# ScalarE activation-table preloading around the rotary sine/cosine step of each chunk

A Trainium2 kernel in raw Bass, reviewed for correctness before it was run.

## The reference

~~~python
import numpy as np
import jax
import jax.numpy as jnp
def _softmax(x, axis=-1):
    return jax.nn.softmax(x, axis=axis)
def _gelu(x):
    return jax.nn.gelu(x, approximate=True)
def _silu(x):
    return jax.nn.silu(x)
def _sigmoid(x):
    return jax.nn.sigmoid(x)
def _layernorm(x, axis=-1, eps=1e-05):
    m = jnp.mean(x, axis=axis, keepdims=True)
    v = jnp.var(x, axis=axis, keepdims=True)
    return (x - m) / jnp.sqrt(v + eps)
def _scatter_add(tgt, idx, src, axis=0):
    return tgt.at[idx].add(src)
def _segment_sum(src, seg, n):
    return jax.ops.segment_sum(src, seg, n)
kernel_name = 'mk_adaln_attn_ffn_d1_seqx_r8_2afba5'
def setup_inputs(seed: int=0):
    np.random.seed(seed)
    _w = jnp.asarray
    def _rec_inputs():
        import jax
        import jax.numpy as jnp
        _rk = jax.random.key(seed)
        x = -0.0003929 + 0.9999 * jax.random.normal(jax.random.fold_in(_rk, 1), (64, 32, 512), jnp.float32)
        _lenS = 32 - jax.random.randint(jax.random.fold_in(_rk, 7), (64,), 0, max(1, 32 // 4) + 1, jnp.int32)
        _lenS2 = 32 - jax.random.randint(jax.random.fold_in(_rk, 8), (64,), 0, max(1, 32 // 4) + 1, jnp.int32)
        pos_BxS = jnp.broadcast_to(jnp.arange(32, dtype=jnp.int32), (64, 32))
        itok_B_0_7 = jax.random.randint(jax.random.fold_in(_rk, 13), (64,), 0, 8, jnp.int32)
        _validS = jnp.arange(32)[None, :] < _lenS[:, None]
        _validS2 = jnp.arange(32)[None, :] < _lenS2[:, None]
        _causal = jnp.tril(jnp.ones((32, 32), dtype=bool))
        mask_BxS_bf1 = jnp.ones((64, 32), dtype=bool)
        return (x, pos_BxS, itok_B_0_7, mask_BxS_bf1)
    x, pos_BxS, itok_B_0_7, mask_BxS_bf1 = _rec_inputs()
    def _L0_cond_setup():
        import jax, jax.numpy as jnp
        import numpy as np
        H, HKV, D, HID = (32, 8, 128, 512)
        THETA = 500000.0
        NAD, R = (8, 16)
        BATCH, T = (4, 128)
        def apply_rope(x, positions, head_dim, theta):
            half = head_dim // 2
            freq = theta ** (-jnp.arange(half, dtype=jnp.float32) / half)
            ang = positions.astype(jnp.float32)[..., None] * freq
            cos = jnp.cos(ang)[:, :, None, :]
            sin = jnp.sin(ang)[:, :, None, :]
            x1, x2 = jnp.split(x, 2, axis=-1)
            out = jnp.concatenate([x1 * cos - x2 * sin, x2 * cos + x1 * sin], axis=-1)
            return out.astype(x.dtype)
        def lora_linear(x, w, a, b, adapter_indices):
            base = jnp.einsum('bti,io->bto', x, w)
            ax = jnp.einsum('bti,bir->btr', x, a[adapter_indices])
            return base + jnp.einsum('btr,bro->bto', ax, b[adapter_indices])
        key = jax.random.key(seed)
        ks = jax.random.split(key, 16)
        s = 0.02
        inp = {'x': jax.random.normal(ks[0], (BATCH, T, HID), jnp.float32), 'attention_mask': jnp.ones((BATCH, T), bool), 'positions': jnp.tile(jnp.arange(T, dtype=jnp.int32)[None, :], (BATCH, 1)), 'adapter_indices': jax.random.randint(ks[1], (BATCH,), 0, NAD, jnp.int32), 'wq': jax.random.normal(ks[2], (HID, H * D), jnp.float32) * s, 'wk': jax.random.normal(ks[3], (HID, HKV * D), jnp.float32) * s, 'wv': jax.random.normal(ks[4], (HID, HKV * D), jnp.float32) * s, 'wo': jax.random.normal(ks[5], (H * D, HID), jnp.float32) * s, 'aq': jax.random.normal(ks[6], (NAD, HID, R), jnp.float32) * 0.01, 'bq': jax.random.normal(ks[7], (NAD, R, H * D), jnp.float32) * 0.01, 'ak': jax.random.normal(ks[8], (NAD, HID, R), jnp.float32) * 0.01, 'bk': jax.random.normal(ks[9], (NAD, R, HKV * D), jnp.float32) * 0.01, 'av': jax.random.normal(ks[10], (NAD, HID, R), jnp.float32) * 0.01, 'bv': jax.random.normal(ks[11], (NAD, R, HKV * D), jnp.float32) * 0.01, 'ao': jax.random.normal(ks[12], (NAD, H * D, R), jnp.float32) * 0.01, 'bo': jax.random.normal(ks[13], (NAD, R, HID), jnp.float32) * 0.01}
        return inp
    _L0_cond_all = _L0_cond_setup()
    _L0_cond_in = {k: v for k, v in _L0_cond_all.items() if k in ('wq', 'wk', 'wv', 'wo', 'aq', 'bq', 'ak', 'bk', 'av', 'bv', 'ao', 'bo')}
    del _L0_cond_all
    def _L0_attn_setup():
        import jax, jax.numpy as jnp
        import numpy as np
        HIDDEN = 512
        HEADS = 32
        D_K = HIDDEN // HEADS
        key = jax.random.key(seed)
        ks = jax.random.split(key, 5)
        scale = 1.0 / np.sqrt(HIDDEN)
        x = jax.random.normal(ks[0], (2, 256, HIDDEN), dtype=jnp.float32)
        w_q = jax.random.uniform(ks[1], (HIDDEN, HIDDEN), jnp.float32, -scale, scale)
        w_k = jax.random.uniform(ks[2], (HIDDEN, HIDDEN), jnp.float32, -scale, scale)
        w_v = jax.random.uniform(ks[3], (HIDDEN, HIDDEN), jnp.float32, -scale, scale)
        w_o = jax.random.uniform(ks[4], (HIDDEN, HIDDEN), jnp.float32, -scale, scale)
        return {'x': x, 'w_q': w_q, 'w_k': w_k, 'w_v': w_v, 'w_o': w_o}
    _L0_attn_all = _L0_attn_setup()
    _L0_attn_in = {k: v for k, v in _L0_attn_all.items() if k in ('w_q', 'w_k', 'w_v', 'w_o')}
    del _L0_attn_all
    def _L0_cond2_setup():
        import jax, jax.numpy as jnp
        import numpy as np
        TOP_K = 2
        LANG_BIAS = 5.0
        SCALING = 32.0 / 16.0
        LANGUAGE_PAD_ID = -1
        key = jax.random.key(seed)
        ks = jax.random.split(key, 6)
        B, T, D, O, E, R = (4, 256, 512, 512, 8, 16)
        x = jax.random.normal(ks[0], (B, T, D), dtype=jnp.float32)
        language_ids = jax.random.randint(ks[1], (B,), 0, E).astype(jnp.int64)
        W = jax.random.normal(ks[2], (O, D), dtype=jnp.float32) * (1.0 / np.sqrt(D))
        Wr = jax.random.normal(ks[3], (E, D), dtype=jnp.float32) * (1.0 / np.sqrt(D))
        A = jax.random.normal(ks[4], (E, R, D), dtype=jnp.float32) * (1.0 / np.sqrt(D))
        Bm = jax.random.normal(ks[5], (O, R), dtype=jnp.float32) * 0.0
        Bm = jnp.broadcast_to(Bm, (E, O, R)) + jax.random.normal(ks[5], (E, O, R), dtype=jnp.float32) * 0.02
        return {'x': x, 'language_ids': language_ids, 'W': W, 'Wr': Wr, 'A': A, 'B': Bm}
    _L0_cond2_all = _L0_cond2_setup()
    _L0_cond2_in = {k: v for k, v in _L0_cond2_all.items() if k in ('W', 'Wr', 'A', 'B')}
    del _L0_cond2_all
    def _L0_ffn_setup():
        import jax, jax.numpy as jnp
        import numpy as np
        D_IN = 512
        D_OUT = 512
        RANK = 16
        NUM_EXPERTS = 8
        TOP_K = 2
        SCALING = 32.0 / RANK
        key = jax.random.key(seed)
        ks = jax.random.split(key, 6)
        x = jax.random.normal(ks[0], (4, 256, D_IN), dtype=jnp.float32)
        W_base = jax.random.normal(ks[1], (D_OUT, D_IN), dtype=jnp.float32) * (1.0 / np.sqrt(D_IN))
        b_base = jax.random.normal(ks[2], (D_OUT,), dtype=jnp.float32) * 0.01
        W_router = jax.random.normal(ks[3], (NUM_EXPERTS, D_IN), dtype=jnp.float32) * 0.01
        A_stack = jax.random.uniform(ks[4], (NUM_EXPERTS, RANK, D_IN), dtype=jnp.float32, minval=-1.0, maxval=1.0) * (1.0 / np.sqrt(D_IN))
        B_stack = jax.random.normal(ks[5], (NUM_EXPERTS, D_OUT, RANK), dtype=jnp.float32) * 0.02
        return {'x': x, 'W_base': W_base, 'b_base': b_base, 'W_router': W_router, 'A_stack': A_stack, 'B_stack': B_stack}
    _L0_ffn_all = _L0_ffn_setup()
    _L0_ffn_in = {k: v for k, v in _L0_ffn_all.items() if k in ('W_base', 'b_base', 'W_router', 'A_stack', 'B_stack')}
    del _L0_ffn_all
    return {'x': x, 'pos_BxS': pos_BxS, 'itok_B_0_7': itok_B_0_7, 'mask_BxS_bf1': mask_BxS_bf1, 'L0_cond_wq': _L0_cond_in['wq'], 'L0_cond_wk': _L0_cond_in['wk'], 'L0_cond_wv': _L0_cond_in['wv'], 'L0_cond_wo': _L0_cond_in['wo'], 'L0_cond_aq': _L0_cond_in['aq'], 'L0_cond_bq': _L0_cond_in['bq'], 'L0_cond_ak': _L0_cond_in['ak'], 'L0_cond_bk': _L0_cond_in['bk'], 'L0_cond_av': _L0_cond_in['av'], 'L0_cond_bv': _L0_cond_in['bv'], 'L0_cond_ao': _L0_cond_in['ao'], 'L0_cond_bo': _L0_cond_in['bo'], 'L0_attn_w_q': _L0_attn_in['w_q'], 'L0_attn_w_k': _L0_attn_in['w_k'], 'L0_attn_w_v': _L0_attn_in['w_v'], 'L0_attn_w_o': _L0_attn_in['w_o'], 'L0_cond2_W': _L0_cond2_in['W'], 'L0_cond2_Wr': _L0_cond2_in['Wr'], 'L0_cond2_A': _L0_cond2_in['A'], 'L0_cond2_B': _L0_cond2_in['B'], 'L0_ffn_W_base': _L0_ffn_in['W_base'], 'L0_ffn_b_base': _L0_ffn_in['b_base'], 'L0_ffn_W_router': _L0_ffn_in['W_router'], 'L0_ffn_A_stack': _L0_ffn_in['A_stack'], 'L0_ffn_B_stack': _L0_ffn_in['B_stack']}
def reference(x, pos_BxS, itok_B_0_7, mask_BxS_bf1, L0_cond_wq, L0_cond_wk, L0_cond_wv, L0_cond_wo, L0_cond_aq, L0_cond_bq, L0_cond_ak, L0_cond_bk, L0_cond_av, L0_cond_bv, L0_cond_ao, L0_cond_bo, L0_attn_w_q, L0_attn_w_k, L0_attn_w_v, L0_attn_w_o, L0_cond2_W, L0_cond2_Wr, L0_cond2_A, L0_cond2_B, L0_ffn_W_base, L0_ffn_b_base, L0_ffn_W_router, L0_ffn_A_stack, L0_ffn_B_stack):
    import jax
    import jax.numpy as jnp
    def _L0_cond_ref(x, attention_mask, positions, adapter_indices, wq, wk, wv, wo, aq, bq, ak, bk, av, bv, ao, bo):
        import jax, jax.numpy as jnp
        import numpy as np
        H, HKV, D, HID = (32, 8, 128, 512)
        THETA = 500000.0
        NAD, R = (8, 16)
        BATCH, T = (4, 128)
        def apply_rope(x, positions, head_dim, theta):
            half = head_dim // 2
            freq = theta ** (-jnp.arange(half, dtype=jnp.float32) / half)
            ang = positions.astype(jnp.float32)[..., None] * freq
            cos = jnp.cos(ang)[:, :, None, :]
            sin = jnp.sin(ang)[:, :, None, :]
            x1, x2 = jnp.split(x, 2, axis=-1)
            out = jnp.concatenate([x1 * cos - x2 * sin, x2 * cos + x1 * sin], axis=-1)
            return out.astype(x.dtype)
        def lora_linear(x, w, a, b, adapter_indices):
            base = jnp.einsum('bti,io->bto', x, w)
            ax = jnp.einsum('bti,bir->btr', x, a[adapter_indices])
            return base + jnp.einsum('btr,bro->bto', ax, b[adapter_indices])
        B, Tt, _ = x.shape
        G = H // HKV
        q = lora_linear(x, wq, aq, bq, adapter_indices).reshape(B, Tt, H, D)
        k = lora_linear(x, wk, ak, bk, adapter_indices).reshape(B, Tt, HKV, D)
        v = lora_linear(x, wv, av, bv, adapter_indices).reshape(B, Tt, HKV, D)
        q = apply_rope(q, positions, D, THETA)
        k = apply_rope(k, positions, D, THETA)
        qg = q.reshape(B, Tt, HKV, G, D)
        scale = 1.0 / np.sqrt(D)
        logits = jnp.einsum('bqhgd,bkhd->bhgqk', qg, k) * scale
        causal = jnp.tril(jnp.ones((Tt, Tt), bool))
        mask = causal[None, None, None] & attention_mask[:, None, None, None, :]
        logits = jnp.where(mask, logits, jnp.finfo(logits.dtype).min)
        p = jax.nn.softmax(logits, axis=-1)
        o = jnp.einsum('bhgqk,bkhd->bqhgd', p, v).reshape(B, Tt, H * D)
        return lora_linear(o, wo, ao, bo, adapter_indices)
    def _L0_attn_ref(x, w_q, w_k, w_v, w_o):
        import jax, jax.numpy as jnp
        import numpy as np
        HIDDEN = 512
        HEADS = 32
        D_K = HIDDEN // HEADS
        B, S, _ = x.shape
        def proj(w):
            y = jnp.einsum('bsd,ed->bse', x, w)
            return y.reshape(B, S, HEADS, D_K).transpose(0, 2, 1, 3)
        q, k, v = (proj(w_q), proj(w_k), proj(w_v))
        scores = jnp.einsum('bhqd,bhkd->bhqk', q, k) / jnp.sqrt(jnp.float32(D_K))
        attn = jax.nn.softmax(scores, axis=-1)
        out = jnp.einsum('bhqk,bhkd->bhqd', attn, v)
        out = out.transpose(0, 2, 1, 3).reshape(B, S, HIDDEN)
        return jnp.einsum('bse,oe->bso', out, w_o)
    def _L0_cond2_ref(x, language_ids, W, Wr, A, B):
        import jax, jax.numpy as jnp
        import numpy as np
        TOP_K = 2
        LANG_BIAS = 5.0
        SCALING = 32.0 / 16.0
        LANGUAGE_PAD_ID = -1
        base = jnp.einsum('btd,od->bto', x, W)
        E = Wr.shape[0]
        logits = jnp.einsum('btd,ed->bte', x.astype(jnp.float32), Wr.astype(jnp.float32))
        expert_targets = language_ids
        valid = expert_targets >= 0
        tgt = jnp.where(valid, expert_targets, 0)
        bias = jax.nn.one_hot(tgt, E, dtype=logits.dtype) * LANG_BIAS
        bias = jnp.where(valid[:, None], bias, 0.0)
        logits = logits + bias[:, None, :]
        topw, topi = jax.lax.top_k(logits, TOP_K)
        weights = jax.nn.softmax(topw, axis=-1)
        gates = jnp.sum(jax.nn.one_hot(topi, E, dtype=weights.dtype) * weights[..., None], axis=-2)
        gates = gates.astype(x.dtype)
        h = jnp.einsum('btd,erd->bter', x, A)
        lora_out = jnp.einsum('bter,bte,eor->bto', h, gates, B)
        return base + SCALING * lora_out
    def _L0_ffn_ref(x, W_base, b_base, W_router, A_stack, B_stack):
        import jax, jax.numpy as jnp
        import numpy as np
        D_IN = 512
        D_OUT = 512
        RANK = 16
        NUM_EXPERTS = 8
        TOP_K = 2
        SCALING = 32.0 / RANK
        orig_shape = x.shape
        xf = x.reshape(-1, D_IN)
        logits = xf @ W_router.T
        probs = jax.nn.softmax(logits, axis=-1)
        topk_p, topk_i = jax.lax.top_k(probs, TOP_K)
        topk_p = topk_p / jnp.sum(topk_p, axis=-1, keepdims=True)
        combine = jnp.sum(jax.nn.one_hot(topk_i, NUM_EXPERTS, dtype=xf.dtype) * topk_p[..., None], axis=1)
        h = jnp.einsum('nd,erd->ner', xf, A_stack)
        h = h * combine[..., None]
        lora_out = jnp.einsum('ner,eor->no', h, B_stack) * SCALING
        base_out = xf @ W_base.T + b_base
        out = base_out + lora_out
        return out.reshape(orig_shape[:-1] + (D_OUT,))
    x = x + _L0_attn_ref(_L0_cond_ref(x, mask_BxS_bf1, pos_BxS, itok_B_0_7, L0_cond_wq, L0_cond_wk, L0_cond_wv, L0_cond_wo, L0_cond_aq, L0_cond_bq, L0_cond_ak, L0_cond_bk, L0_cond_av, L0_cond_bv, L0_cond_ao, L0_cond_bo), L0_attn_w_q, L0_attn_w_k, L0_attn_w_v, L0_attn_w_o)
    x = x + _L0_ffn_ref(_L0_cond2_ref(x, itok_B_0_7, L0_cond2_W, L0_cond2_Wr, L0_cond2_A, L0_cond2_B), L0_ffn_W_base, L0_ffn_b_base, L0_ffn_W_router, L0_ffn_A_stack, L0_ffn_B_stack)
    return x
_drawn_inputs = setup_inputs
def setup_inputs(seed=0):
    import zlib
    import numpy as np
    out = dict(_drawn_inputs(seed))
    spreads = {}
    factors = {'L0_cond_wq': 8.0,
     'L0_cond_wk': 8.0,
     'L0_cond_aq': 8.0,
     'L0_cond_bq': 8.0,
     'L0_cond_ak': 8.0,
     'L0_cond_bk': 8.0,
     'L0_cond_av': 8.0,
     'L0_cond_bv': 8.0,
     'L0_cond_ao': 8.0,
     'L0_cond_bo': 8.0,
     'L0_attn_w_q': 8.0,
     'L0_attn_w_k': 8.0,
     'L0_cond2_Wr': 5.096,
     'L0_ffn_b_base': 8.0}
    for name, (base, spread) in spreads.items():
        noise = np.random.default_rng([zlib.crc32(name.encode()), seed]).standard_normal(out[name].shape)
        drawn = base * np.exp(spread * noise) if base else spread * noise
        out[name] = jnp.asarray(drawn.astype(out[name].dtype))
    for name, factor in factors.items():
        out[name] = (out[name] * factor).astype(out[name].dtype)
    return out
~~~

## The kernel before

This version passed the check below.

Parts that the change does not touch are left out, as marked.

~~~python
from contextlib import ExitStack
import numpy as np
import concourse.bass as bass
from concourse import mybir
ALU = mybir.AluOpType
ACT = mybir.ActivationFunctionType
AX = mybir.AxisListType
F32 = mybir.dt.float32
F32R = mybir.dt.float32r
I32 = mybir.dt.int32
U8 = mybir.dt.uint8
B, T, DM = 64, 32, 512
TOKENS = B * T
P = 128
CT = 512
CHUNKS = TOKENS // CT
TILES = CT // P
KC = DM // P
KVH, GROUP, HD = 8, 4, 128
E, R = 8, 16
HEADS2, HD2 = 32, 16
THETA = 500000.0
LANG_BIAS, SCALING = 5.0, 2.0
FLT_MAX = 3.4028234663852886e38
PIECE = 5 * P
SLOTS = 11
RAWS = 3
PRIMED = 1
CONTENTS = [13, 13, 13, 10, 10, 10, 9, 9, 10, 10, 11]
SLOT_BASE = [sum(CONTENTS[:s]) for s in range(SLOTS)]
LORA_A_SLOTS = [8, 9, 10]
WO_FIRST = {6: 0, 7: 0, 8: 1, 9: 1, 10: 1}
QKV2_FIRST = 8
OUT2_PIECES = [(3, 8), (4, 8), (5, 8), (7, 8)]
BO_PIECE = (10, 9)
ROUTED = [
# ... lines 37 to 39 left out
HEAD_ORDER = [8, 9, 0, 1, 10, 2, 3, 4, 5]
STEP_ORDER = [0, 1, 2, 3, 4, 5, 10, 6, 7, 8, 9]
EPI_ORDER = [10, 6, 7, 8, 9]
MID_PIECES = [(3, 9), (4, 9), (5, 9), (10, 10)]
def _per_raw(n):
    return [len(range(r, n, RAWS)) for r in range(RAWS)]
RAW_HEAD, RAW_STEP, RAW_EPI, RAW_B, RAW_MID = map(_per_raw, (9, SLOTS, 5, 3, 4))
RAW_CHUNK = [8 * s + e + 4 * b + m + h
             for s, e, b, m, h in zip(RAW_STEP, RAW_EPI, RAW_B, RAW_MID, RAW_HEAD)]
def raw_use(c, part, j, k=0):
    r = j % RAWS
    before = j // RAWS
    if part == "prologue":
        return r, before
    n = before + RAW_HEAD[r] + c * RAW_CHUNK[r]
    if part == "step":
        return r, n + k * RAW_STEP[r]
    n = n + KVH * RAW_STEP[r]
    if part == "epi":
        return r, n
    n = n + RAW_EPI[r]
    if part == "b":
        return r, n + k * RAW_B[r]
    n = n + KC * RAW_B[r]
    if part == "mid":
        return r, n
    return r, n + RAW_MID[r]
PROJ = {"k": (0, 0), "v": (1, 0), "q0": (2, 0), "q1": (3, 0), "q2": (0, 1), "q3": (1, 1), "vT": (2, 1)}
WOUT = {"ho": (3, 0), "y0": (0, 0), "y1": (1, 0), "y2": (2, 0), "y3": (3, 1)}
N_LORA, N_PROJ, N_WO, N_ROUTE = [1, 1, 1, 0], [2, 2, 2, 1], [1, 1, 1, 2], [1, 1, 1, 1]
RING_CHUNK = [a + KVH * (b + w) + KC + 1 + 2 * r
              for a, b, w, r in zip(N_LORA, N_PROJ, N_WO, N_ROUTE)]
def ring_use(c, part, which, k=0):
    if part == "proj":
        b, at = PROJ[which]
        done = 0 if isinstance(k, int) and k == 0 else k - 1
        n = k * N_PROJ[b] + done * N_WO[b] + at + N_LORA[b]
    elif part == "wo":
        b, at = WOUT[which]
        n = (KVH if isinstance(k, int) and k == KVH else k + 1) * N_PROJ[b] + (k - 1) * N_WO[b] + at + N_LORA[b]
    elif part == "lora":
        b, n = which, 0
    else:
        b = which
        n = N_LORA[b] + KVH * (N_PROJ[b] + N_WO[b])
        if part == "b":
            n = n + k
        else:
            n = n + KC
            if part == "route":
                n = n + 1 + k * N_ROUTE[b]
    return b, n + c * RING_CHUNK[b]
C_FREQ, C_SIGN, C_EID, C_EVEN, C_ODD = range(5)
C_HM = 5
C_TIE = 13
C_E = 21
C_CAUSAL = 29
C_IDENT = 61
C_COLS = C_IDENT + P
def constants():
    p = np.arange(P)
    half = HD // 2
    c = np.zeros((P, C_COLS), np.float32)
    freq = np.float32(THETA) ** (-np.arange(half, dtype=np.float32) / np.float32(half))
    c[:, C_FREQ] = freq[p % half]
    c[:, C_SIGN] = np.where(p < half, -1.0, 1.0)
    c[:, C_EID] = p // R
    c[:, C_EVEN] = (p // HD2) % 2 == 0
    c[:, C_ODD] = (p // HD2) % 2 == 1
    c[:, C_HM:C_HM + 8] = (p // HD2)[:, None] == np.arange(8)
    c[:, C_TIE:C_TIE + 8] = 8 - np.arange(8)
    c[:, C_E:C_E + 8] = np.arange(8)
    c[:, C_CAUSAL:C_CAUSAL + T] = (p % T)[:, None] >= np.arange(T)
    c[:, C_IDENT:] = np.eye(P)
    return c
TWO_PI = 2 * np.pi
ROUND = 1.5 * 2.0 ** 23
PI_A = 6.28125
PI_B = float(np.float32(np.float32((TWO_PI - PI_A) * 2 ** 20).astype(np.int64) / 2 ** 20))
PI_C = float(np.float32(TWO_PI - PI_A - PI_B))
PI_IN = 3.1415925
N_TABLE = 11
N_ROUTING = 17
class Chain:
    def __init__(self, eng, sem, base):
        self.eng, self.sem, self.base, self.n = eng, sem, base, 0
    def then(self, ins):
        ins.then_inc(self.sem, 1)
        self.n += 1
        self.eng.wait_ge(self.sem, self.base + self.n)
def build(nc, xT, pos, idx, idx_tile, mask, bias, consts, stream, outT):
    with ExitStack() as ctx:
        def sb(name, shape, dt=F32):
            return ctx.enter_context(nc.sbuf_tensor(name, shape, dt))
        def sem(name):
            return ctx.enter_context(nc.semaphore(name))
        w_hi_t = [sb(f"w_hi{s}", [P, PIECE], F32R) for s in range(SLOTS)]
        w_lo_t = [sb(f"w_lo{s}", [P, PIECE], F32R) for s in range(SLOTS)]
        raw = [sb(f"raw{r}", [P, PIECE]) for r in range(RAWS)]
        act_hi = [sb(f"act_hi{i}", [P, KC, CT], F32R) for i in range(2)]
        act_lo = [sb(f"act_lo{i}", [P, KC, CT], F32R) for i in range(2)]
        q_hi, q_lo = sb("q_hi", [P, GROUP, CT], F32R), sb("q_lo", [P, GROUP, CT], F32R)
        k_hi, k_lo = sb("k_hi", [P, CT], F32R), sb("k_lo", [P, CT], F32R)
        v_hi, v_lo = sb("v_hi", [P, TILES, P], F32R), sb("v_lo", [P, TILES, P], F32R)
        p_hi, p_lo = sb("p_hi", [P, TILES * GROUP, 4, T], F32R), sb("p_lo", [P, TILES * GROUP, 4, T], F32R)
        o_hi, o_lo = sb("o_hi", [P, GROUP, CT], F32R), sb("o_lo", [P, GROUP, CT], F32R)
        h_hi, h_lo = sb("h_hi", [P, 3, CT], F32R), sb("h_lo", [P, 3, CT], F32R)
        x_res = sb("x_res", [P, KC, CT])
        y_acc = sb("y_acc", [P, KC + 1, CT])
        cos_t, sin_t = sb("cos_t", [P, CT]), sb("sin_t", [P, CT])
        own = sb("own", [P, CT])
        r_cos, r_sin = sb("r_cos", [P, 2, CT]), sb("r_sin", [P, 2, CT])
        roped = r_cos
        q2_hi, q2_lo = r_cos[:, 0, :], r_cos[:, 1, :]
        odd_f, o2_f = r_sin[:, 0, :], r_sin[:, 1, :]
        x_next = [r_cos[:, 0, :], r_cos[:, 1, :], r_sin[:, 0, :], r_sin[:, 1, :]]
        h_f = sb("h_f", [P, 2, CT])
        v_f = h_f[:, 0, :]
        sT = sb("sT", [P, TILES * GROUP, T])
        sc = sb("sc", [P, TILES * GROUP, T])
        pT = sb("pT", [P, TILES * GROUP, T])
        pos_i = pT[:, :, :].rearrange("p a b -> p (a b)").bitcast(I32)
        idx_i = sc[:, :, :].rearrange("p a b -> p (a b)").bitcast(I32)
        s_max, s_sum, s_inv = (sb(n, [P, TILES * GROUP]) for n in ("s_max", "s_sum", "s_inv"))
        mask_u = sb("mask_u", [P, TILES, T], U8)
        mask_f = sb("mask_f", [P, TILES, T])
        cst = sb("cst", [P, C_COLS])
        ffn_b = sb("ffn_b", [P, KC])
        idx_ti = sb("idx_ti", [P, TILES], I32)
        idx_tf = sb("idx_tf", [P, TILES])
        lang = sb("lang", [P, TILES, E])
        rt = {n: sb("rt_" + n, [P, TILES, E]) for n in ("l", "eq", "one", "l2", "two", "gate")}
        rs = {n: sb("rs_" + n, [P, TILES]) for n in ("m1", "m2", "c", "d", "e", "s", "w1", "w2")}
        gate_x, gate_t = sT[:, :, :].rearrange("p a (e r) -> p (a e) r", e=2)\
            .rearrange("p (a e) r -> p a e r", a=TILES), pT[:, :, :].rearrange("p a b -> p (a b)")
        ring = [ctx.enter_context(nc.psum_tensor(f"ring{b}", [P, CT], F32)) for b in range(4)]
        att = ctx.enter_context(nc.psum_tensor("att", [P, TILES, CT], F32))
        ring_full = [sem(f"ring_full{b}") for b in range(4)]
        ring_free = [sem(f"ring_free{b}") for b in range(4)]
        raw_full = [sem(f"raw_full{r}") for r in range(RAWS)]
        raw_free = [sem(f"raw_free{r}") for r in range(RAWS)]
        w_hi_ok = [sem(f"w_hi_ok{s}") for s in range(SLOTS)]
        w_ok = [sem(f"w_ok{s}") for s in range(SLOTS)]
        ld_const, ld_x, ld_pos, ld_idx = (sem(n) for n in ("ld_const", "ld_x", "ld_pos", "ld_idx"))
        ld_mask, ld_tile, ld_res, stored = (sem(n) for n in ("ld_mask", "ld_tile", "ld_res", "stored"))
        act_hi_ok = [sem(f"act_hi_ok{i}") for i in range(2)]
        act_ok = [[sem(f"act_ok{i}{a}") for a in range(KC)] for i in range(2)]
        own_ok, y_zero, table, masking, zeroed, trig_ok = (sem(n) for n in ("own_ok", "y_zero", "table", "masking", "zeroed", "trig_ok"))
        h_f_ok, h_hi_ok, h_ok = (sem(n) for n in ("h_f_ok", "h_hi_ok", "h_ok"))
        rope_part, rope_sum, qk_hi_ok, qk_ok = (sem(n) for n in ("rope_part", "rope_sum", "qk_hi_ok", "qk_ok"))
        v_hi_ok, s_full, s_evac, smax, exp_ok = (sem(n) for n in ("v_hi_ok", "s_full", "s_evac", "smax", "exp_ok"))
        p_hi_ok, p_ok, pv_full, o_hi_ok, o_ok = (sem(n) for n in ("p_hi_ok", "p_ok", "pv_full", "o_hi_ok", "o_ok"))
        q2_hi_ok, k2_hi_ok, qx_ok = (sem(n) for n in ("q2_hi_ok", "k2_hi_ok", "qx_ok"))
        pv2_full, odd_ok, o2_ok, o2_hi_ok, o2_lo_ok = (sem(n) for n in ("pv2_full", "odd_ok", "o2_ok", "o2_hi_ok", "o2_lo_ok"))
        routing, gating, route_exp, gate_ok, base_full, f_sum = (sem(n) for n in ("routing", "gating", "route_exp", "gate_ok", "base_full", "f_sum"))
        ident = cst[:, C_IDENT:C_IDENT + P]
        QK = {"k": 0, "q0": 1, "q1": 2, "q2": 3, "q3": 4}
        def f(ap):
            return ap.bitcast(F32)
        def w_count(c, s, content):
            return c * CONTENTS[s] + (content + 1)
        def step_of(c, k):
            return c * KVH + k
        def soft(c, group):
            return c * 16 + group
        block = ctx.enter_context(nc.Block())
        @block.sync
        def _(sp):
            def load(c, part, j, slot, content, k=0):
                r, n = raw_use(c, part, j, k)
                sp.wait_ge(raw_free[r], n + PRIMED)
                src = stream[bass.ds(content + SLOT_BASE[slot], 1)].rearrange("o p n -> (o p) n")
                sp.dma_start(raw[r][:, :], src).then_inc(raw_full[r], 16)
            def load_head(c, part, pieces=range(len(HEAD_ORDER))):
                for j in pieces:
                    load(c, part, j, HEAD_ORDER[j], 0)
            sp.dma_start(cst[:, :], consts).then_inc(ld_const, 16)
            sp.dma_start(ffn_b[:, :], bias).then_inc(ld_const, 16)
            def chunk_of(dram, c):
                return dram[bass.ds(c, 1)].rearrange("o p n -> (o p) n")
            def load_next(c):
                for a in range(KC):
                    sp.dma_start(x_next[a], chunk_of(xT, c)[:, a * CT:(a + 1) * CT]).then_inc(ld_x, 16)
                sp.dma_start(idx_i, chunk_of(idx, c)).then_inc(ld_idx, 16)
                sp.dma_start(mask_u[:, :, :].rearrange("p a t -> p (a t)"), chunk_of(mask, c)).then_inc(ld_mask, 16)
                sp.dma_start(idx_ti[:, :], chunk_of(idx_tile, c)).then_inc(ld_tile, 16)
            sp.sem_inc(stored, 16 * PRIMED)
            load_next(0)
            sp.dma_start(pos_i, chunk_of(pos, 0)).then_inc(ld_pos, 16)
            load_head(0, "prologue")
            with sp.Fori(0, CHUNKS) as c:
                sp.wait_ge(f_sum, c * KC + PRIMED)
                sp.dma_start(x_res[:, :, :].rearrange("p a t -> p (a t)"), chunk_of(xT, c)).then_inc(ld_res, 16)
                def step(k):
                    for j, s in enumerate(STEP_ORDER):
                        load(c, "step", j, s, k + WO_FIRST[s] if s in WO_FIRST else k + 1, k)
                step(0)
                with sp.Fori(1, KVH) as k:
                    step(k)
                for j, s in enumerate(EPI_ORDER):
                    load(c, "epi", j, s, KVH + WO_FIRST[s])
                with sp.Fori(0, KC) as hb:
                    for s in range(3):
                        load(c, "b", s, s, hb + QKV2_FIRST + 1, hb)
                for j, (s, content) in enumerate(MID_PIECES):
                    load(c, "mid", j, s, content)
                for a in range(KC):
                    sp.wait_ge(act_ok[0][a], c * 2 + 2)
                load_next(c + 1)
                load_head(c, "head", range(6))
                sp.wait_ge(h_f_ok, c * 6 + 6)
                sp.dma_start(pos_i, chunk_of(pos, c + 1)).then_inc(ld_pos, 16)
                load_head(c, "head", range(6, len(HEAD_ORDER)))
                sp.wait_ge(f_sum, c * KC + KC + PRIMED)
                sp.dma_start(outT[bass.ds(c, 1)].rearrange("o p n -> (o p) n"),
                             y_acc[:, 0:KC, :].rearrange("p a t -> p (a t)")).then_inc(stored, 16)
            sp.wait_ge(stored, 16 * (CHUNKS + PRIMED))
        @block.tensor
        def _(pe):
            def three(out, w, x, start, stop):
                nc.tensor.matmul(out, w[0], x[0], start=start, stop=False)
                nc.tensor.matmul(out, w[1], x[0], start=False, stop=False)
                return nc.tensor.matmul(out, w[0], x[1], start=False, stop=stop)
            def w(s, a, n=P):
                return w_hi_t[s][:, a:a + n], w_lo_t[s][:, a:a + n]
            def open_bank(use):
                b, n = use
                pe.wait_ge(ring_free[b], n + PRIMED)
                return ring[b]
# ... lines 269 to 362 left out
                    if j == 1:
                        weights(c, *BO_PIECE)
                        pe.wait_ge(h_ok, c * 6 + 4)
                    if j:
                        up(j - 1)
                up(KC - 1)
                def proj2(s, hb, ready=None):
                    use = ring_use(c, "b", s, hb)
                    out = open_bank(use)
                    weights(c, s, hb + QKV2_FIRST)
                    block_of(out[:, :], s, (act_hi[1], act_lo[1]), ready=ready).then_inc(ring_full[use[0]], 1)
                def scores2(hb, q, first=False):
                    quad = (c * KC + hb) * 2 + q
                    b, n = ring_use(c, "b", 1, hb)
                    pe.wait_ge(ring_free[b], n + 1 + PRIMED)
                    pe.wait_ge(qx_ok, (quad + 1) * 3)
                    pe.wait_ge(s_evac, soft(c, hb * 2 + 8 + q) * 4)
                    if not first:
                        pe.wait_ge(o2_ok, (quad - 1) * 2 + PRIMED)
                    scores_and(k_hi, k_lo, None)
                def values2(hb, q, last=False):
                    if q == 0:
                        b, n = ring_use(c, "b", 3, hb)
                        pe.wait_ge(ring_free[b], n + 1 + PRIMED)
                    pe.wait_ge(p_ok, soft(c, hb * 2 + 9 + q) * 4)
                    pe.wait_ge(s_evac, soft(c, hb * 2 + (9 if last else 10) + q) * 4)
                    if last:
                        pe.wait_ge(o2_ok, ((c * KC + hb) * 2 + q) * 2 + PRIMED)
                    for t in range(TILES):
                        ins = values(t)
                    ins.then_inc(pv2_full, 1)
                def turn_v2(hb):
                    b, n = ring_use(c, "b", 2, hb)
                    pe.wait_ge(ring_free[b], n + 1 + PRIMED)
                    turn_v(ring_use(c, "b", 3, hb))
                def out2(a, blocks=range(KC)):
                    pe.wait_ge(o2_lo_ok, c * KC + a + 1 + PRIMED)
                    for j in blocks:
                        s, content = OUT2_PIECES[j]
                        use = ring_use(c, "out2", j)
                        if a == 0:
                            open_bank(use)
                            weights(c, s, content)
                        ins = block_of(ring[use[0]][:, :], s, (o_hi, o_lo), part=(a,))
                        if a == KC - 1:
                            ins.then_inc(ring_full[use[0]], 1)
                def head_block(hb, last=False):
                    if last:
                        out2(0, range(3))
                    else:
                        proj2(0, hb + 1)
                    scores2(hb, 1)
                    if last:
                        out2(0, (3,))
                        out2(1)
                    else:
                        proj2(1, hb + 1)
                    values2(hb, 0)
                    if last:
                        out2(2)
                    else:
                        proj2(2, hb + 1)
                        scores2(hb + 1, 0)
                        turn_v2(hb + 1)
                    values2(hb, 1, last)
                proj2(0, 0, (act_ok[1], c * 2 + 1))
                proj2(1, 0)
                proj2(2, 0)
                scores2(0, 0, True)
                turn_v2(0)
                with pe.Fori(0, KC - 1) as hb:
                    head_block(hb)
                head_block(KC - 1, True)
                out2(KC - 1)
                for layer, ((sa, ca), pieces) in enumerate(ROUTED):
                    x = act_hi[layer], act_lo[layer]
                    weights(c, sa, ca)
                    use = ring_use(c, "route", 0, layer)
                    out = open_bank(use)
                    for a in range(KC):
                        pe.wait_ge(act_ok[layer][a], c * 2 + 2)
                        last = three(out[:, :], w(sa, KC * P + (a + 1) * E - P),
                                     (x[0][:, a, :], x[1][:, a, :]), a == 0, a == KC - 1)
                    last.then_inc(ring_full[use[0]], 1)
                    logits_sb = use
                    use = ring_use(c, "route", 1, layer)
                    out = open_bank(use)
                    block_of(out[:, :], sa, x).then_inc(ring_full[use[0]], 1)
                    def turn(which, src):
                        use = ring_use(c, "route", which, layer)
                        out = open_bank(use)
                        for t in range(TILES):
                            last = nc.tensor.transpose(out[:, t * P:(t + 1) * P], src(t), ident)
                        last.then_inc(ring_full[use[0]], 1)
                    pe.wait_ge(ring_free[logits_sb[0]], logits_sb[1] + 1 + PRIMED)
                    turn(2, lambda t: h_f[:, 1 - layer, t * P:(t + 1) * P])
                    for j, (s, content) in enumerate(pieces):
                        if j == KC // 2:
                            pe.wait_ge(gate_ok, c * 2 + layer + 1)
                            turn(3, lambda t: gate_x[:, t, :, :].rearrange("p e r -> p (e r)"))
                        weights(c, s, content)
                        block_of(att[:, j, :], s, x, stop=False)
                    pe.wait_ge(h_ok, c * 6 + 5 + layer)
                    for j, (s, content) in enumerate(pieces):
                        three(att[:, j, :], w(s, KC * P), (h_hi[:, 1 + layer, :], h_lo[:, 1 + layer, :]),
                              False, True).then_inc(base_full, 1)
        @block.scalar
        def _(act):
            def copy(out, in_, scale=1.0):
                return nc.scalar.activation(out, in_, ACT.Copy, scale=scale)
            def split(c, part, j, slot, content, k=0):
                r, n = raw_use(c, part, j, k)
                act.wait_ge(raw_full[r], (n + 1) * 16)
                copy(w_hi_t[slot][:, :], raw[r][:, :]).then_inc(w_hi_ok[slot], 1)
            def split_head(c, part, which):
                for j, s in enumerate(HEAD_ORDER):
                    if s in which:
                        split(c, part, j, s, 0)
            def full(use):
                act.wait_ge(ring_full[use[0]], use[1] + 1)
                return ring[use[0]]
            def hidden(c, fill, at):
                act.wait_ge(h_f_ok, c * 6 + fill + 1)
                copy(h_hi[:, at, :], h_f[:, fill % 2, :]).then_inc(h_hi_ok, 1)
            def turned_v(use):
                out = full(use)
                copy(v_hi[:, :, :], out[:, :].rearrange("p (t d) -> p t d", t=TILES)).then_inc(v_hi_ok, 1)
            def scores_out(group):
                act.wait_ge(s_full, group + 1)
                for b in range(2):
                    rows = slice(T * b, T * b + T)
                    src = att[rows, :, :].rearrange("p a (g t) -> p (a g) t", g=GROUP)[:, :, T * b:T * b + T]
                    copy(sT[rows, :, :], src).then_inc(s_evac, 1)
            def exponent(group, scale):
                act.wait_ge(smax, group * 8 + 4)
                nc.scalar.activation(sc[:, :, :], sc[:, :, :], ACT.Exp, scale=scale).then_inc(exp_ok, 1)
            def probs_hi(group):
                act.wait_ge(smax, group * 8 + 8)
                for b in range(4):
                    rows = slice(T * b, T * b + T)
                    copy(p_hi[rows, :, b, :], pT[rows, :, :]).then_inc(p_hi_ok, 1)
            def take_next(c):
                for a in range(KC):
                    act.wait_ge(ld_x, (c * KC + KC) * 16)
                    copy(act_hi[0][:, a, :], x_next[a]).then_inc(act_hi_ok[0], 1)
            take_next(0)
            split_head(0, "prologue", HEAD_ORDER)
            act.wait_ge(ld_const, 32)
            act.wait_ge(zeroed, 2)
            with act.Fori(0, CHUNKS) as c:
                hidden(c, 0, 0)
                act.wait_ge(table, c * N_TABLE + N_TABLE)
                nc.scalar.activation(sin_t[:, :], r_sin[:, 0, :], ACT.Sin, scale=cst[:, C_SIGN:C_SIGN + 1])\
                    .then_inc(trig_ok, 1)
                nc.scalar.activation(cos_t[:, :], r_sin[:, 1, :], ACT.Sin).then_inc(trig_ok, 1)
                for j in (1, 2):
                    hidden(c, j, j)
                def attention_out(k):
                    for t in range(TILES):
                        act.wait_ge(pv_full, step_of(c, k - 1) * TILES + t + 1)
                        copy(o_hi[:, :, t * P:(t + 1) * P],
                             att[:, t, :].rearrange("p (g n) -> p g n", g=GROUP)).then_inc(o_hi_ok, 1)
                def qk_out(k, name, dst):
                    act.wait_ge(rope_sum, step_of(c, k) * 5 + QK[name] + 1)
                    copy(dst, roped[:, QK[name] % 2, :]).then_inc(qk_hi_ok, 1)
                def step(k, first=False):
                    qk_out(k, "k", k_hi[:, :])
                    split(c, "step", 0, 0, k + 1, k)
                    use = ring_use(c, "proj", "v", k)
                    if first:
                        act.wait_ge(h_ok, c * 6 + 3)
                    copy(v_f, full(use)[:, :]).then_inc(ring_free[use[0]], 1)
                    split(c, "step", 1, 1, k + 1, k)
                    qk_out(k, "q0", q_hi[:, 0, :])
                    split(c, "step", 2, 2, k + 1, k)
                    qk_out(k, "q1", q_hi[:, 1, :])
                    if not first:
                        attention_out(k)
                    split(c, "step", 3, 3, k + 1, k)
                    qk_out(k, "q2", q_hi[:, 2, :])
                    split(c, "step", 4, 4, k + 1, k)
                    qk_out(k, "q3", q_hi[:, 3, :])
                    turned_v(ring_use(c, "proj", "vT", k))
                    split(c, "step", 5, 5, k + 1, k)
                    def next_wo(j, name):
                        if not first:
                            full(ring_use(c, "wo", name, k))
                        split(c, "step", j, STEP_ORDER[j], None, k)
                    next_wo(6, "ho")
                    next_wo(7, "y0")
                    group = soft(c, k)
                    if first:
                        next_wo(8, "y1")
                    scores_out(group)
                    if first:
                        next_wo(9, "y2")
                    exponent(group, HD ** -0.5)
                    next_wo(*((10, "y3") if first else (8, "y1")))
                    probs_hi(group)
                    if not first:
                        next_wo(9, "y2")
                        next_wo(10, "y3")
                step(0, True)
                with act.Fori(1, KVH) as k:
                    step(k)
                attention_out(KVH)
                full(ring_use(c, "wo", "ho", KVH))
                split(c, "epi", 0, EPI_ORDER[0], None)
                hidden(c, 3, 0)
                for j in range(KC):
                    b, n = ring_use(c, "wo", f"y{j}", KVH)
                    act.wait_ge(ring_free[b], n + 1 + PRIMED)
                    copy(act_hi[1][:, j, :], y_acc[:, j, :]).then_inc(act_hi_ok[1], 1)
                    split(c, "epi", 1 + j, EPI_ORDER[1 + j], None)
                def spread(q, heads=range(GROUP)):
                    for h in heads:
                        col = C_HM + GROUP * q + h
                        last = copy(q_hi[:, h, :], q2_hi, cst[:, col:col + 1])
                    if h == GROUP - 1:
                        last.then_inc(qx_ok, 1)
                def split_b(s, hb):
                    split(c, "b", s, s, None, hb)
                def take_q(hb):
                    use = ring_use(c, "b", 0, hb)
                    copy(q2_hi.bitcast(F32R), full(use)[:, :]).then_inc(q2_hi_ok, 1)
                def take_k(hb):
                    use = ring_use(c, "b", 1, hb)
                    copy(k_hi[:, :], full(use)[:, :]).then_inc(k2_hi_ok, 1)
                def spread_first(hb, heads):
                    act.wait_ge(q2_hi_ok, c * KC + hb + 1)
                    spread(0, heads)
                def take_v(hb):
                    use = ring_use(c, "b", 2, hb)
                    copy(v_f, full(use)[:, :]).then_inc(ring_free[use[0]], 1)
                def odd_heads(hb, q):
                    act.wait_ge(pv2_full, (c * KC + hb) * 2 + q + 1)
                    for j in range(2):
                        rows = slice(64 * q + 32 * j, 64 * q + 32 * j + 32)
                        copy(odd_f[rows, :].rearrange("p (a n) -> p a n", a=TILES),
                             att[rows, :, (2 * j + 1) * P:(2 * j + 2) * P],
                             cst[rows, C_ODD:C_ODD + 1]).then_inc(odd_ok, 1)
                def head_block(hb, last=False):
                    quad = (c * KC + hb) * 2
                    group = soft(c, hb * 2 + 8)
                    turned_v(ring_use(c, "b", 3, hb))
                    if not last:
                        act.wait_ge(qx_ok, (quad + 2) * 3)
                        take_q(hb + 1)
                        split_b(0, hb + 1)
                    probs_hi(group)
                    scores_out(group + 1)
                    if not last:
                        take_k(hb + 1)
                        split_b(1, hb + 1)
                        spread_first(hb + 1, range(2))
                    exponent(group + 1, HD2 ** -0.5)
                    if not last:
                        spread(0, range(2, GROUP))
                    odd_heads(hb, 0)
                    if not last:
                        take_v(hb + 1)
                        split_b(2, hb + 1)
                    probs_hi(group + 1)
                    if not last:
                        scores_out(group + 2)
                        spread(1)
# ... lines 629 to 653 left out
                def routed(layer, while_choosing):
# ... lines 655 to 657 left out
                    act.wait_ge(routing, (c * 2 + layer) * N_ROUTING + 12)
                    nc.scalar.activation(rs["e"][:, :], rs["d"][:, :], ACT.Exp).then_inc(route_exp, 1)
                    use = ring_use(c, "route", 3, layer)
                    copy(gate_t, full(use)[:, :]).then_inc(ring_free[use[0]], 1)
# ... lines 662 to 673 left out
        def _(dve):
# ... lines 675 to 729 left out
            def take_next(c):
                for a in (1, 3):
                    lo_block(0, a, x_next[a], c * 8)
                dve.wait_ge(ld_idx, (c + 1) * 16)
                ts(own[:, :], idx_i, cst[:, C_EID:C_EID + 1], None, ALU.is_equal).then_inc(own_ok, 1)
            take_next(0)
            with dve.Fori(0, CHUNKS) as c:
# ... lines 737 to 743 left out
                ang, turns, cosa = r_cos[:, 0, :], r_cos[:, 1, :], r_sin[:, 1, :]
                chain.then(ts(ang, pos_i, cst[:, C_FREQ:C_FREQ + 1], None, ALU.mult))
                chain.then(ts(turns, ang, 1 / TWO_PI, ROUND, ALU.mult, ALU.add))
                chain.then(ts(turns, turns, -ROUND, None, ALU.add))
# ... lines 748 to 760 left out
                dve.wait_ge(ld_mask, (c + 1) * 16)
                causal = cst[:, C_CAUSAL:C_CAUSAL + T].unsqueeze(1).to_broadcast([P, TILES, T])
                chain.then(tt(mask_f[:, :, :], mask_u[:, :, :], causal, ALU.mult))
                chain.then(ts(mask_f[:, :, :], mask_f[:, :, :], -1.0, FLT_MAX, ALU.add, ALU.mult))
                dve.wait_ge(ld_tile, (c + 1) * 16)
                chain.then(nc.vector.tensor_copy(idx_tf[:, :], idx_ti[:, :]))
                chain.then(tt(lang[:, :, :], cst[:, C_E:C_E + E].unsqueeze(1).to_broadcast([P, TILES, E]),
                              idx_tf[:, :].unsqueeze(2).to_broadcast([P, TILES, E]), ALU.is_equal))
                assert chain.n == 4
# ... lines 770 to 853 left out
                def spread_lo(q):
                    for h in range(2):
                        col = C_HM + GROUP * q + h
                        last = ts(q_lo[:, h, :], q2_lo, cst[:, col:col + 1], None, ALU.mult)
                    last.then_inc(qx_ok, 1)
                def take_q(hb):
# ... lines 860 to 870 left out
                def extract(hb, q):
                    for j in range(2):
                        rows = slice(64 * q + 32 * j, 64 * q + 32 * j + 32)
                        dve.wait_ge(odd_ok, ((c * KC + hb) * 2 + q) * 2 + j + 1)
                        stt(out=o2_f[rows, :].rearrange("p (a n) -> p a n", a=TILES),
                            in0=att[rows, :, 2 * j * P:(2 * j + 1) * P], scalar=cst[rows, C_EVEN:C_EVEN + 1],
                            in1=odd_f[rows, :].rearrange("p (a n) -> p a n", a=TILES),
                            op0=ALU.mult, op1=ALU.add).then_inc(o2_ok, 1)
# ... lines 879 to 918 left out
                def routed(layer):
# ... lines 920 to 922 left out
                    def wide(ap):
                        return ap[:, :].unsqueeze(2).to_broadcast([P, TILES, E])
                    tie = cst[:, C_TIE:C_TIE + E].unsqueeze(1).to_broadcast([P, TILES, E])
                    if layer == 0:
                        ins = stt(out=rt["l"][:, :, :], in0=lang[:, :, :], scalar=LANG_BIAS, in1=src,
# ... lines 928 to 980 left out
        def _(pool):
# ... lines 982 to 1013 left out
            with pool.Fori(0, CHUNKS) as c:
# ... lines 1015 to 1044 left out
                def spread_lo(hb, q):
# ... lines 1046 to 1048 left out
                    for h in (2, 3):
                        col = C_HM + GROUP * q + h
                        last = nc.gpsimd.tensor_tensor(q_lo[:, h, :], q2_lo, cst[:, col:col + 1].to_broadcast([P, CT]),
                                                       ALU.mult)
                    last.then_inc(qx_ok, 1)
# ... lines 1054 to 1138 left out
def kernel(**inputs):
# ... lines 1140 to 1144 left out
    for name, v in layouts(a).items():
        v = np.ascontiguousarray(v)
        arrays[f"in_{name}"] = v
        args[name] = nc.dram_tensor(f"in_{name}", v.shape, mybir.dt.from_np(v.dtype), kind="ExternalInput").ap()
    args["outT"] = nc.dram_tensor("out_T", (CHUNKS, P, KC * CT), F32, kind="ExternalOutput").ap()
# ... lines 1150 to 1154 left out
~~~

## The change

ScalarE alternates between Sin, once per chunk, and Exp, used by the softmaxes and the routing. The change issues a one-column dummy activation of the coming function ahead of the real one. The table switch then falls where the engine would otherwise wait for its operands: Sin is loaded at the top of each chunk, before the wait on the angle table, and Exp right after the two sine evaluations. The dummy reads a constant column and writes a scratch column that nothing uses.

~~~diff
--- before.py
+++ after.py
@@ -154,8 +154,9 @@
         odd_f, o2_f = r_sin[:, 0, :], r_sin[:, 1, :]
         x_next = [r_cos[:, 0, :], r_cos[:, 1, :], r_sin[:, 0, :], r_sin[:, 1, :]]
         h_f = sb("h_f", [P, 2, CT])
         v_f = h_f[:, 0, :]
+        table_in = sb("table_in", [P, 1])
         sT = sb("sT", [P, TILES * GROUP, T])
         sc = sb("sc", [P, TILES * GROUP, T])
         pT = sb("pT", [P, TILES * GROUP, T])
         pos_i = pT[:, :, :].rearrange("p a b -> p (a b)").bitcast(I32)
@@ -469,8 +470,10 @@
         @block.scalar
         def _(act):
             def copy(out, in_, scale=1.0):
                 return nc.scalar.activation(out, in_, ACT.Copy, scale=scale)
+            def load_table(function):
+                nc.scalar.activation(table_in[:, :], cst[:, C_EVEN:C_EVEN + 1], function)
             def split(c, part, j, slot, content, k=0):
                 r, n = raw_use(c, part, j, k)
                 act.wait_ge(raw_full[r], (n + 1) * 16)
                 copy(w_hi_t[slot][:, :], raw[r][:, :]).then_inc(w_hi_ok[slot], 1)
@@ -509,13 +512,15 @@
             split_head(0, "prologue", HEAD_ORDER)
             act.wait_ge(ld_const, 32)
             act.wait_ge(zeroed, 2)
             with act.Fori(0, CHUNKS) as c:
+                load_table(ACT.Sin)
                 hidden(c, 0, 0)
                 act.wait_ge(table, c * N_TABLE + N_TABLE)
                 nc.scalar.activation(sin_t[:, :], r_sin[:, 0, :], ACT.Sin, scale=cst[:, C_SIGN:C_SIGN + 1])\
                     .then_inc(trig_ok, 1)
                 nc.scalar.activation(cos_t[:, :], r_sin[:, 1, :], ACT.Sin).then_inc(trig_ok, 1)
+                load_table(ACT.Exp)
                 for j in (1, 2):
                     hidden(c, j, j)
                 def attention_out(k):
                     for t in range(TILES):
~~~

## The check

The check is the build for the chip, then a run in the instruction-level simulator with its race detector on. The run must end, and the outputs must be finite and agree with the reference within bounds. The ways it can end:

A. it passes
B. a data race: two accesses to the same memory (SBUF, PSUM or DRAM) that nothing orders, a PSUM bank conflict among them
C. a semaphore race: a wait that different increments can meet, or an increment or clear that is not ordered with a wait and can change what the wait sees
D. deadlock or hang: instructions wait on each other for ever, whether the build finds the cycle, the simulator stops, or the run times out
E. NaN or inf turns up in an output or on the way
F. wrong values: finite, but they differ from the reference by more than the check allows
G. a read of memory that was never written or still holds another tile's data, or an access out of bounds
H. the build refuses the kernel: no space, an operand or instruction that the hardware rules do not allow, or a check of the builder such as low-precision accumulation
I. the chip stops the program with an error

## The review, before the run

The change adds one SBUF tensor, `table_in` of shape [P, 1], and two ScalarE instructions per chunk. It adds no semaphore, increment or wait. What can break is the scratch write, the constant read, space, and the function arguments.

**Scratch writes (least trust).** `table_in` is written only by ScalarE, in `load_table`, and nothing reads it, so read-after-write and write-after-read cannot occur. Write-after-write can. Each of the four trips writes the column twice, with no `then_inc`.

From the Exp write of trip c to the Sin write of trip c+1 there is an order. `hidden(c, 1, 1)` and `hidden(c, 2, 2)` follow the Exp load and raise `h_hi_ok`. The first step then waits on `act.wait_ge(h_ok, c * 6 + 3)`, the completion count for the three hidden fills. An increment on a later ScalarE instruction covers earlier ones; `spread` already relies on this with a single increment after several copies.

From the Sin write to the Exp write of the same trip no semaphore provably orders the two. Between them stand the wait on `h_f_ok`, one copy, the wait on `table`, and the two real Sin activations. The shown waits are for VectorE work that need not depend on the dummy. The omitted VectorE lines might consume `h_hi_ok` before finishing the table, which would order the pair, but that cannot be relied on.

What remains is ScalarE's own order. Its queue is strict FIFO, both writes cover the same 128 partitions and the same column, and three activations lie between them. The measured same-engine hazard in the Trainium skill's VectorE page is a read after a write, which the kernel guards with `Chain` and `q2_hi_ok`. No such read exists here. A detector that demands a semaphore even for two writes of one engine would report this pair; two separate columns would remove the question.

**Constant read.** `cst` is filled by one DMA. `act.wait_ge(ld_const, 32)` stands before the loop and covers both increments of 16 on that semaphore. Nothing rewrites `cst`. Safe.

**Semaphore counts.** `trig_ok` still gets two increments per chunk, `h_hi_ok` its old count, and `table` is still awaited at `c * N_TABLE + N_TABLE`. No wait value moves. Safe.

**Deadlock.** `load_table` waits for nothing, so it can delay ScalarE but cannot close a cycle.

**Space.** The shown allocations add up to 212,068 bytes per partition:
- weight slots 56,320 and raw buffers 7,680;
- activations 32,768;
- q, k, v, p, o and h pairs 69,632;
- `x_res` and `y_acc` 18,432;
- rotary, `own` and `h_f` buffers 18,432;
- score buffers 6,144;
- small tensors 2,660.

The SBUF page's size table leaves about 208 KiB. Several hundred bytes remain before padding. Rounding every small tensor to 32 bytes still leaves over 500. Four more bytes fit, but the margin is thin.

**Numerics and operands.** `C_EVEN` holds 0 or 1. Sin of 0 or 1 lies well inside the range of the reduced angles, and Exp gives 1 or about 2.718. All values are finite and none reach an output. Input and output are both [128, 1] fp32 in SBUF, start at partition 0 and are element-aligned. Every byte read was written.

**Table state.** The Copy activations between the dummy and the real Sin force no switch, because the ScalarE page lists copy as filler in every set. Even if a switch occurred, only time would change, since the build loads a table before any activation that needs one.

**Other buffers.** `r_sin`, `sin_t`, `cos_t` and `h_f` keep the same producers, consumers and waits, and PSUM is untouched.

The one open suspicion is the same-engine double write, closed by ScalarE's in-order execution rather than by a semaphore.

Chances: A 0.59, B 0.34, C 0.01, D 0.01, E 0.01, F 0.01, G 0.01, H 0.02, I 0.00.

Forecast: A

## The result

The version failed with a data race.

~~~text
RaceCondition: Single-core race (core 0)
WRITE(table_in) without proper synchronization with prior op WRITE(table_in) which is Activation instruction #14, but this WRITE is only synchronized with Activation instructions through #10.
Prior Instruction I-2090 : ACT Activation out=[dt.float32@table_in_set:[[1, 128], [1, 1]]] in=[dt.float32@cst_set+3:[[189, 128], [1, 1]], 0, 1, 0] func=ActivationFunctionType.Sin 
Current Instruction I-2104 : ACT Activation out=[dt.float32@table_in_set:[[1, 128], [1, 1]]] in=[dt.float32@cst_set+3:[[189, 128], [1, 1]], 0, 1, 0] func=ActivationFunctionType.Exp 
~~~

## The repair

A later version passed the same check. Against the failing version:

~~~diff
--- before.py
+++ after.py
@@ -179,19 +179,20 @@
         ring_free = [sem(f"ring_free{b}") for b in range(4)]
         raw_full = [sem(f"raw_full{r}") for r in range(RAWS)]
         raw_free = [sem(f"raw_free{r}") for r in range(RAWS)]
         w_hi_ok = [sem(f"w_hi_ok{s}") for s in range(SLOTS)]
         w_ok = [sem(f"w_ok{s}") for s in range(SLOTS)]
         ld_const, ld_x, ld_pos, ld_idx = (sem(n) for n in ("ld_const", "ld_x", "ld_pos", "ld_idx"))
         ld_mask, ld_tile, ld_res, stored = (sem(n) for n in ("ld_mask", "ld_tile", "ld_res", "stored"))
         act_hi_ok = [sem(f"act_hi_ok{i}") for i in range(2)]
         act_ok = [[sem(f"act_ok{i}{a}") for a in range(KC)] for i in range(2)]
-        own_ok, y_zero, table, masking, zeroed, trig_ok = (sem(n) for n in ("own_ok", "y_zero", "table", "masking", "zeroed", "trig_ok"))
+        own_ok, y_zero, table, masking, zeroed, trig_ok, table_loaded = (
+            sem(n) for n in ("own_ok", "y_zero", "table", "masking", "zeroed", "trig_ok", "table_loaded"))
         h_f_ok, h_hi_ok, h_ok = (sem(n) for n in ("h_f_ok", "h_hi_ok", "h_ok"))
         rope_part, rope_sum, qk_hi_ok, qk_ok = (sem(n) for n in ("rope_part", "rope_sum", "qk_hi_ok", "qk_ok"))
         v_hi_ok, s_full, s_evac, smax, exp_ok = (sem(n) for n in ("v_hi_ok", "s_full", "s_evac", "smax", "exp_ok"))
         p_hi_ok, p_ok, pv_full, o_hi_ok, o_ok = (sem(n) for n in ("p_hi_ok", "p_ok", "pv_full", "o_hi_ok", "o_ok"))
         q2_hi_ok, k2_hi_ok, qx_ok = (sem(n) for n in ("q2_hi_ok", "k2_hi_ok", "qx_ok"))
         pv2_full, odd_ok, o2_ok, o2_hi_ok, o2_lo_ok = (sem(n) for n in ("pv2_full", "odd_ok", "o2_ok", "o2_hi_ok", "o2_lo_ok"))
         routing, gating, route_exp, gate_ok, base_full, f_sum = (sem(n) for n in ("routing", "gating", "route_exp", "gate_ok", "base_full", "f_sum"))
         ident = cst[:, C_IDENT:C_IDENT + P]
         QK = {"k": 0, "q0": 1, "q1": 2, "q2": 3, "q3": 4}
@@ -465,20 +466,22 @@
                         block_of(att[:, j, :], s, x, stop=False)
                     pe.wait_ge(h_ok, c * 6 + 5 + layer)
                     for j, (s, content) in enumerate(pieces):
                         three(att[:, j, :], w(s, KC * P), (h_hi[:, 1 + layer, :], h_lo[:, 1 + layer, :]),
                               False, True).then_inc(base_full, 1)
         @block.scalar
         def _(act):
             def copy(out, in_, scale=1.0):
                 return nc.scalar.activation(out, in_, ACT.Copy, scale=scale)
-            def load_table(function):
-                nc.scalar.activation(table_in[:, :], cst[:, C_EVEN:C_EVEN + 1], function)
+            def load_table(function, count):
+                nc.scalar.activation(table_in[:, :], cst[:, C_EVEN:C_EVEN + 1], function)\
+                    .then_inc(table_loaded, 1)
+                act.wait_ge(table_loaded, count)
             def split(c, part, j, slot, content, k=0):
                 r, n = raw_use(c, part, j, k)
                 act.wait_ge(raw_full[r], (n + 1) * 16)
                 copy(w_hi_t[slot][:, :], raw[r][:, :]).then_inc(w_hi_ok[slot], 1)
             def split_head(c, part, which):
                 for j, s in enumerate(HEAD_ORDER):
                     if s in which:
                         split(c, part, j, s, 0)
             def full(use):
@@ -507,25 +510,25 @@
             def take_next(c):
                 for a in range(KC):
                     act.wait_ge(ld_x, (c * KC + KC) * 16)
                     copy(act_hi[0][:, a, :], x_next[a]).then_inc(act_hi_ok[0], 1)
             take_next(0)
             split_head(0, "prologue", HEAD_ORDER)
             act.wait_ge(ld_const, 32)
             act.wait_ge(zeroed, 2)
             with act.Fori(0, CHUNKS) as c:
-                load_table(ACT.Sin)
+                load_table(ACT.Sin, c * 2 + 1)
                 hidden(c, 0, 0)
                 act.wait_ge(table, c * N_TABLE + N_TABLE)
                 nc.scalar.activation(sin_t[:, :], r_sin[:, 0, :], ACT.Sin, scale=cst[:, C_SIGN:C_SIGN + 1])\
                     .then_inc(trig_ok, 1)
                 nc.scalar.activation(cos_t[:, :], r_sin[:, 1, :], ACT.Sin).then_inc(trig_ok, 1)
-                load_table(ACT.Exp)
+                load_table(ACT.Exp, c * 2 + 2)
                 for j in (1, 2):
                     hidden(c, j, j)
                 def attention_out(k):
                     for t in range(TILES):
                         act.wait_ge(pv_full, step_of(c, k - 1) * TILES + t + 1)
                         copy(o_hi[:, :, t * P:(t + 1) * P],
                              att[:, t, :].rearrange("p (g n) -> p g n", g=GROUP)).then_inc(o_hi_ok, 1)
                 def qk_out(k, name, dst):
                     act.wait_ge(rope_sum, step_of(c, k) * 5 + QK[name] + 1)
~~~

## Which parts matter

Each of these was run through the same check:

- only the part of the repair at lines 188 to 188 (from `own_ok, y_zero, table, masking, zeroed, trig_ok = (sem(n) for n in ("o`) of the failing version: failed with a data race, as before

## Why

**The fault.** `load_table` writes the same column each time it is called:

`nc.scalar.activation(table_in[:, :], cst[:, C_EVEN:C_EVEN + 1], function)`

The instruction has no `then_inc`, and no wait follows it. It is called twice per trip, as `load_table(ACT.Sin)` and then `load_table(ACT.Exp)`. The two writes have the same destination bytes and no semaphore of their own.

**How the message arises.** ScalarE's activations before the loop can be counted. `take_next(0)` issues KC = 4 copies, #1 to #4. `split_head(0, "prologue", HEAD_ORDER)` issues nine more, #5 to #13. The Sin load of the first trip is therefore #14, which is the prior instruction in the message.

The same trip then issues the copy in `hidden(c, 0, 0)` (#15), the two real Sin evaluations (#16 and #17) and the Exp load (#18). That Exp load is the current instruction.

The detector asks how far ScalarE's earlier work is known to be complete when #18 issues. The waits in between are on `h_f_ok` and on `table`, and no printed ScalarE line raises either. With these and the waits before the loop taken together, coverage reaches only #10, which is the sixth head split (slot 2).

Had the `table` count depended on the `h_hi_ok` increment of #15, coverage would have reached #15 and taken in #14. It does not. The increments on #16 and #17 are not awaited by ScalarE before #18. Issue order within the engine does not count for the detector, so #14 and #18 are two unordered writes.

**The repair.** Three pieces belong together:
- The semaphore `table_loaded` is declared.
- `load_table` attaches `.then_inc(table_loaded, 1)` to the dummy activation and then runs `act.wait_ge(table_loaded, count)`.
- The calls pass `c * 2 + 1` and `c * 2 + 2`.

In trip c the Sin load raises the count to 2c + 1 and the Exp load raises it to 2c + 2. The fourth trip ends at 8. Each wait is met by exactly the write just before it, so no later write to `table_in` can issue before the earlier one has finished.

The declaration alone was run and failed with the same race. The order therefore comes from the increment and the wait, and the declaration only makes them possible. No line of the repair is unrelated.

The repair creates a real order; it does not hide the access from the detector. That order protects no data, because nothing reads `table_in`. Its price is that ScalarE stops for each dummy to complete.

**What is not settled.** No run shows which wait carried the coverage to #10. One candidate stands before the loop: #13 waits in `split` for the load with j = 8, and that load waits for `raw_free[2]` to reach 3, which, if each count after the primed one is one release, means that the buffer read by #10 (j = 5) had been released. No run shows whether the wait after the Exp load is needed, since the way from the Exp load to the next trip's Sin load passes `act.wait_ge(h_ok, c * 6 + 3)`. A separate column for each function would remove the pair named in the message, leaving only writes of one function in successive trips; not run.

## On a chip

Only the checker objects, as far as the code shows: nothing reads `table_in`, so whichever write lands last, no result changes. The Trainium skill's PSUM page also says that ScalarE's queue is strict FIFO, but the argument rests on the column being unused. No chip run is shown.

## The review in hindsight

The review found the exact pair: "From the Sin write to the Exp write of the same trip no semaphore provably orders the two." It even named the condition for failure, a detector that demands a semaphore for two writes of one engine. It then chose A with B at 0.34.

The step that went wrong is "closed by ScalarE's in-order execution rather than by a semaphore". It assumed, unchecked, that the detector counts engine order. It took the kernel's same-engine guards to exist only for reads after writes.

The visible code gave that assumption no support. `Chain.then` increments and waits, on the same engine, after every instruction passed to it. `spread_first` makes ScalarE wait on `q2_hi_ok`, which ScalarE's own copy raised. A kernel that passed by paying for such waits gives no ground for trusting bare engine order on a new pair.

The argument that no value is read speaks to harm on a chip. The check asks whether anything orders the two accesses.

Its hedge that omitted VectorE lines might consume `h_hi_ok` could not be settled from the visible code; the message shows that no such order existed.

## What to carry to other kernels

A scratch destination that nothing reads still counts as memory for the race detector: two writes to it from ScalarE need a wait that covers the earlier one, or an explicit drain, between them. When a change adds dummy or warm-up instructions, list every pair that shares a destination, across call sites and loop trips, and find the wait on the issuing engine that covers the earlier write. Declaring a semaphore is not enough, as the partial run shows; in the version that passed, the increment sits on the write and the wait comes before the next one. Judge what the check demands apart from what would harm a chip.
